# Deeper software pipelining of the two expert passes: down projections issued LAG experts behind the up projections, with the y copy-back and residual steps rescheduled

A Trainium2 kernel in raw Bass, reviewed for correctness before it was run.

## The reference

~~~python
import numpy as np
import jax
import jax.numpy as jnp
def _softmax(x, axis=-1):
    return jax.nn.softmax(x, axis=axis)
def _gelu(x):
    return jax.nn.gelu(x, approximate=True)
def _silu(x):
    return jax.nn.silu(x)
def _sigmoid(x):
    return jax.nn.sigmoid(x)
def _layernorm(x, axis=-1, eps=1e-05):
    m = jnp.mean(x, axis=axis, keepdims=True)
    v = jnp.var(x, axis=axis, keepdims=True)
    return (x - m) / jnp.sqrt(v + eps)
def _scatter_add(tgt, idx, src, axis=0):
    return tgt.at[idx].add(src)
def _segment_sum(src, seg, n):
    return jax.ops.segment_sum(src, seg, n)
kernel_name = 'mk_flamingo_gated_d2_seqx_r8_eb2b2c'
def setup_inputs(seed: int=0):
    np.random.seed(seed)
    _w = jnp.asarray
    def _rec_inputs():
        import jax
        import jax.numpy as jnp
        _rk = jax.random.key(seed)
        x = 7.22e-05 + 1 * jax.random.normal(jax.random.fold_in(_rk, 1), (32, 128, 128), jnp.float32)
        _lenS = 128 - jax.random.randint(jax.random.fold_in(_rk, 7), (32,), 0, max(1, 128 // 4) + 1, jnp.int32)
        _lenS2 = 77 - jax.random.randint(jax.random.fold_in(_rk, 8), (32,), 0, max(1, 77 // 4) + 1, jnp.int32)
        _ctx_1024P = jax.random.normal(jax.random.fold_in(_rk, 11), (32, 16, 128), jnp.float32)
        _ctx_1024c = jax.random.dirichlet(jax.random.fold_in(_rk, 511), 0.3 * jnp.ones((16,), jnp.float32), (32, 77))
        _ctx_1024t = jnp.einsum('bsk,bkd->bsd', _ctx_1024c, _ctx_1024P)
        _ctx_1024t = _ctx_1024t * jax.lax.rsqrt(jnp.mean(jnp.square(_ctx_1024t)) + 1e-12) * 0.953939
        ctx_1024 = 4.13588e-05 + 0.999923 * (_ctx_1024t + 0.3 * jax.random.normal(jax.random.fold_in(_rk, 611), (32, 77, 128), jnp.float32))
        _validS = jnp.arange(128)[None, :] < _lenS[:, None]
        _validS2 = jnp.arange(77)[None, :] < _lenS2[:, None]
        _causal = jnp.tril(jnp.ones((128, 128), dtype=bool))
        mask_SxS2_bk1 = jnp.broadcast_to(_validS2[0:1, :], (128, 77))
        _g = jax.random.normal(jax.random.fold_in(_rk, 9001), (2, 2), jnp.float32)
        _g = jnp.sign(_g) * jnp.maximum(jnp.abs(_g), 1.0) + (_g == 0) * 1.0
        g_xattn = _g[0]
        g_ffn = _g[1]
        return (x, ctx_1024, mask_SxS2_bk1, g_xattn, g_ffn)
    x, ctx_1024, mask_SxS2_bk1, g_xattn, g_ffn = _rec_inputs()
    def _L0_xattn_setup():
        import jax, jax.numpy as jnp
        import numpy as np
        INPUT_DIM = 128
        OUTPUT_DIM = 128
        B, LQ, LKV = (4, 256, 256)
        SCALE = float(np.sqrt(INPUT_DIM))
        key = jax.random.key(seed)
        k1, k2, k3, k4, k5 = jax.random.split(key, 5)
        s = 1.0 / np.sqrt(INPUT_DIM)
        return {'x1': jax.random.normal(k1, (B, LQ, INPUT_DIM), dtype=jnp.float32), 'x2': jax.random.normal(k2, (B, LKV, INPUT_DIM), dtype=jnp.float32), 'w_q': jax.random.normal(k3, (OUTPUT_DIM, INPUT_DIM), dtype=jnp.float32) * s, 'w_k': jax.random.normal(k4, (OUTPUT_DIM, INPUT_DIM), dtype=jnp.float32) * s, 'w_v': jax.random.normal(k5, (OUTPUT_DIM, INPUT_DIM), dtype=jnp.float32) * s}
    _L0_xattn_all = _L0_xattn_setup()
    _L0_xattn_in = {k: v for k, v in _L0_xattn_all.items() if k in ('w_q', 'w_k', 'w_v')}
    del _L0_xattn_all
    def _L0_ffn_setup():
        import jax, jax.numpy as jnp
        import numpy as np
        E = 8
        D = 128
        H = 256
        TOP_K = 2
        key = jax.random.key(seed)
        k_x, k_g, k_w1, k_w2 = jax.random.split(key, 4)
        B, S = (4, 256)
        inp = {'input': jax.random.normal(k_x, (B, S, D), dtype=jnp.float32), 'Wg': jax.random.normal(k_g, (D, E), dtype=jnp.float32) * 0.02, 'W1': jax.random.normal(k_w1, (E, D, H), dtype=jnp.float32) * 0.02, 'b1': jnp.zeros((E, H), dtype=jnp.float32), 'W2': jax.random.normal(k_w2, (E, H, D), dtype=jnp.float32) * 0.02, 'b2': jnp.zeros((E, D), dtype=jnp.float32)}
        return inp
    _L0_ffn_all = _L0_ffn_setup()
    _L0_ffn_in = {k: v for k, v in _L0_ffn_all.items() if k in ('Wg', 'W1', 'b1', 'W2', 'b2')}
    del _L0_ffn_all
    def _L1_xattn_setup():
        import jax, jax.numpy as jnp
        import numpy as np
        import math
        D_MODEL = 128
        NUM_HEADS = 16
        D_K = D_MODEL // NUM_HEADS
        B, S = (4, 256)
        key = jax.random.key(seed)
        ks = jax.random.split(key, 12)
        q = jax.random.normal(ks[0], (B, S, D_MODEL), dtype=jnp.float32)
        k = jax.random.normal(ks[1], (B, S, D_MODEL), dtype=jnp.float32)
        v = jax.random.normal(ks[2], (B, S, D_MODEL), dtype=jnp.float32)
        mask = jnp.triu(jnp.ones((S, S), dtype=bool), k=1)
        limit = math.sqrt(6.0 / (D_MODEL + D_MODEL))
        def xavier(kk):
            return jax.random.uniform(kk, (D_MODEL, D_MODEL), jnp.float32, -limit, limit)
        blim = 1.0 / math.sqrt(D_MODEL)
        def bias(kk):
            return jax.random.uniform(kk, (D_MODEL,), jnp.float32, -blim, blim)
        return {'q': q, 'k': k, 'v': v, 'mask': mask, 'wq': xavier(ks[3]), 'bq': bias(ks[4]), 'wk': xavier(ks[5]), 'bk': bias(ks[6]), 'wv': xavier(ks[7]), 'bv': bias(ks[8]), 'wo': xavier(ks[9]), 'bo': bias(ks[10])}
    _L1_xattn_all = _L1_xattn_setup()
    _L1_xattn_in = {k: v for k, v in _L1_xattn_all.items() if k in ('wq', 'bq', 'wk', 'bk', 'wv', 'bv', 'wo', 'bo')}
    del _L1_xattn_all
    def _L1_ffn_setup():
        import jax, jax.numpy as jnp
        import numpy as np
        TOP_K = 2
        ROUTE_SCALE = 1.0
        EPS = 1e-20
        B, S, D = (2, 64, 128)
        E = 8
        F = 96
        FS = 96 * 1
        key = jax.random.key(seed)
        ks = jax.random.split(key, 9)
        s = 0.02
        return {'hidden_states': jax.random.normal(ks[0], (B, S, D), dtype=jnp.float32), 'W_gate_router': jax.random.normal(ks[1], (D, E), dtype=jnp.float32) * s, 'expert_bias': jnp.zeros((E,), dtype=jnp.float32), 'Wg': jax.random.normal(ks[2], (E, D, F), dtype=jnp.float32) * s, 'Wu': jax.random.normal(ks[3], (E, D, F), dtype=jnp.float32) * s, 'Wd': jax.random.normal(ks[4], (E, F, D), dtype=jnp.float32) * s, 'Wg_s': jax.random.normal(ks[5], (D, FS), dtype=jnp.float32) * s, 'Wu_s': jax.random.normal(ks[6], (D, FS), dtype=jnp.float32) * s, 'Wd_s': jax.random.normal(ks[7], (FS, D), dtype=jnp.float32) * s}
    _L1_ffn_all = _L1_ffn_setup()
    _L1_ffn_in = {k: v for k, v in _L1_ffn_all.items() if k in ('W_gate_router', 'expert_bias', 'Wg', 'Wu', 'Wd', 'Wg_s', 'Wu_s', 'Wd_s')}
    del _L1_ffn_all
    return {'x': x, 'ctx_1024': ctx_1024, 'mask_SxS2_bk1': mask_SxS2_bk1, 'g_xattn': g_xattn, 'g_ffn': g_ffn, 'L0_xattn_w_q': _L0_xattn_in['w_q'], 'L0_xattn_w_k': _L0_xattn_in['w_k'], 'L0_xattn_w_v': _L0_xattn_in['w_v'], 'L0_ffn_Wg': _L0_ffn_in['Wg'], 'L0_ffn_W1': _L0_ffn_in['W1'], 'L0_ffn_b1': _L0_ffn_in['b1'], 'L0_ffn_W2': _L0_ffn_in['W2'], 'L0_ffn_b2': _L0_ffn_in['b2'], 'L1_xattn_wq': _L1_xattn_in['wq'], 'L1_xattn_bq': _L1_xattn_in['bq'], 'L1_xattn_wk': _L1_xattn_in['wk'], 'L1_xattn_bk': _L1_xattn_in['bk'], 'L1_xattn_wv': _L1_xattn_in['wv'], 'L1_xattn_bv': _L1_xattn_in['bv'], 'L1_xattn_wo': _L1_xattn_in['wo'], 'L1_xattn_bo': _L1_xattn_in['bo'], 'L1_ffn_W_gate_router': _L1_ffn_in['W_gate_router'], 'L1_ffn_expert_bias': _L1_ffn_in['expert_bias'], 'L1_ffn_Wg': _L1_ffn_in['Wg'], 'L1_ffn_Wu': _L1_ffn_in['Wu'], 'L1_ffn_Wd': _L1_ffn_in['Wd'], 'L1_ffn_Wg_s': _L1_ffn_in['Wg_s'], 'L1_ffn_Wu_s': _L1_ffn_in['Wu_s'], 'L1_ffn_Wd_s': _L1_ffn_in['Wd_s']}
def reference(x, ctx_1024, mask_SxS2_bk1, g_xattn, g_ffn, L0_xattn_w_q, L0_xattn_w_k, L0_xattn_w_v, L0_ffn_Wg, L0_ffn_W1, L0_ffn_b1, L0_ffn_W2, L0_ffn_b2, L1_xattn_wq, L1_xattn_bq, L1_xattn_wk, L1_xattn_bk, L1_xattn_wv, L1_xattn_bv, L1_xattn_wo, L1_xattn_bo, L1_ffn_W_gate_router, L1_ffn_expert_bias, L1_ffn_Wg, L1_ffn_Wu, L1_ffn_Wd, L1_ffn_Wg_s, L1_ffn_Wu_s, L1_ffn_Wd_s):
    import jax
    import jax.numpy as jnp
    def _L0_xattn_ref(x1, x2, w_q, w_k, w_v):
        import jax, jax.numpy as jnp
        import numpy as np
        INPUT_DIM = 128
        OUTPUT_DIM = 128
        B, LQ, LKV = (4, 256, 256)
        SCALE = float(np.sqrt(INPUT_DIM))
        q = jnp.einsum('bsi,oi->bso', x1, w_q)
        k = jnp.einsum('bti,oi->bto', x2, w_k)
        v = jnp.einsum('bti,oi->bto', x2, w_v)
        scores = jnp.einsum('bsd,btd->bst', q, k) / SCALE
        attn = jax.nn.softmax(scores, axis=-1)
        out = jnp.einsum('bst,btd->bsd', attn, v)
        return out
    def _L0_ffn_ref(input, Wg, W1, b1, W2, b2):
        import jax, jax.numpy as jnp
        import numpy as np
        E = 8
        D = 128
        H = 256
        TOP_K = 2
        logits = jnp.einsum('bsd,de->bse', input, Wg)
        probs = jax.nn.softmax(logits, axis=-1)
        top_vals, top_idx = jax.lax.top_k(probs, TOP_K)
        top_vals = top_vals / jnp.sum(top_vals, axis=-1, keepdims=True)
        onehot = jax.nn.one_hot(top_idx, E, dtype=input.dtype)
        mask = jnp.sum(onehot, axis=2)
        scores = jnp.sum(onehot * top_vals[..., None], axis=2)
        xm = input[None] * jnp.moveaxis(mask, -1, 0)[..., None]
        h = jnp.einsum('ebsd,edh->ebsh', xm, W1) + b1[:, None, None, :]
        h = jax.nn.relu(h)
        y = jnp.einsum('ebsh,ehd->ebsd', h, W2) + b2[:, None, None, :]
        out = jnp.sum(y * jnp.moveaxis(scores, -1, 0)[..., None], axis=0)
        return out
    def _L1_xattn_ref(q, k, v, mask, wq, bq, wk, bk, wv, bv, wo, bo):
        import jax, jax.numpy as jnp
        import numpy as np
        import math
        D_MODEL = 128
        NUM_HEADS = 16
        D_K = D_MODEL // NUM_HEADS
        B, S = (4, 256)
        b = q.shape[0]
        def proj(x, w, bb):
            return (jnp.einsum('bsd,ed->bse', x, w) + bb).reshape(b, -1, NUM_HEADS, D_K).transpose(0, 2, 1, 3)
        qh = proj(q, wq, bq)
        kh = proj(k, wk, bk)
        vh = proj(v, wv, bv)
        scores = jnp.einsum('bhqd,bhkd->bhqk', qh, kh) / math.sqrt(D_K)
        scores = jnp.where(mask, jnp.float32(-1000000000.0), scores)
        probs = jax.nn.softmax(scores, axis=-1)
        out = jnp.einsum('bhqk,bhkd->bhqd', probs, vh)
        out = out.transpose(0, 2, 1, 3).reshape(b, -1, D_MODEL)
        return jnp.einsum('bsd,ed->bse', out, wo) + bo
    def _L1_ffn_ref(hidden_states, W_gate_router, expert_bias, Wg, Wu, Wd, Wg_s, Wu_s, Wd_s):
        import jax, jax.numpy as jnp
        import numpy as np
        TOP_K = 2
        ROUTE_SCALE = 1.0
        EPS = 1e-20
        B, S, D = (2, 64, 128)
        E = 8
        F = 96
        FS = 96 * 1
        b, s, d = hidden_states.shape
        x = hidden_states.reshape(-1, d)
        T = x.shape[0]
        logits = x @ W_gate_router
        scores = jax.nn.sigmoid(logits.astype(jnp.float32))
        _, sel = jax.lax.top_k(scores + expert_bias, TOP_K)
        top_scores = jnp.take_along_axis(scores, sel, axis=1)
        top_scores = top_scores / (top_scores.sum(-1, keepdims=True) + EPS)
        top_scores = top_scores * ROUTE_SCALE
        shared = jax.nn.silu(x @ Wg_s) * (x @ Wu_s) @ Wd_s
        tok = jnp.repeat(jnp.arange(T), TOP_K)
        exp = sel.reshape(-1)
        w = top_scores.reshape(-1)
        xr = x[tok]
        h = jax.nn.silu(jnp.einsum('nd,edf->enf', xr, Wg)) * jnp.einsum('nd,edf->enf', xr, Wu)
        out_all = jnp.einsum('enf,efd->end', h, Wd)
        routed = out_all[exp, jnp.arange(exp.shape[0])]
        routed = (routed.astype(jnp.float32) * w[:, None]).astype(hidden_states.dtype)
        out = shared.at[tok].add(routed)
        return out.reshape(b, s, d)
    x = x + jnp.tanh(g_xattn[0]) * _L0_xattn_ref(_layernorm(x, axis=-1), ctx_1024, L0_xattn_w_q, L0_xattn_w_k, L0_xattn_w_v)
    x = x + jnp.tanh(g_ffn[0]) * _L0_ffn_ref(_layernorm(x, axis=-1), L0_ffn_Wg, L0_ffn_W1, L0_ffn_b1, L0_ffn_W2, L0_ffn_b2)
    x = x + jnp.tanh(g_xattn[1]) * _L1_xattn_ref(_layernorm(x, axis=-1), ctx_1024, ctx_1024, mask_SxS2_bk1, L1_xattn_wq, L1_xattn_bq, L1_xattn_wk, L1_xattn_bk, L1_xattn_wv, L1_xattn_bv, L1_xattn_wo, L1_xattn_bo)
    x = x + jnp.tanh(g_ffn[1]) * _L1_ffn_ref(_layernorm(x, axis=-1), L1_ffn_W_gate_router, L1_ffn_expert_bias, L1_ffn_Wg, L1_ffn_Wu, L1_ffn_Wd, L1_ffn_Wg_s, L1_ffn_Wu_s, L1_ffn_Wd_s)
    return x
_drawn_inputs = setup_inputs
def setup_inputs(seed=0):
    import zlib
    import numpy as np
    out = dict(_drawn_inputs(seed))
    spreads = {'g_ffn': (-1.0, 0.6),
     'L0_ffn_b1': (0.0, 0.8),
     'L0_ffn_b2': (0.0, 0.1),
     'L1_ffn_expert_bias': (0.0, 0.8)}
    factors = {'L0_ffn_W1': 3.059,
     'L1_xattn_bq': 4.397,
     'L1_xattn_bk': 8.0,
     'L1_ffn_W_gate_router': 8.0,
     'L1_ffn_Wg': 8.0,
     'L1_ffn_Wu': 8.0,
     'L1_ffn_Wd': 8.0,
     'L1_ffn_Wg_s': 8.0,
     'L1_ffn_Wu_s': 8.0,
     'L1_ffn_Wd_s': 8.0}
    for name, (base, spread) in spreads.items():
        noise = np.random.default_rng([zlib.crc32(name.encode()), seed]).standard_normal(out[name].shape)
        drawn = base * np.exp(spread * noise) if base else spread * noise
        out[name] = jnp.asarray(drawn.astype(out[name].dtype))
    for name, factor in factors.items():
        out[name] = (out[name] * factor).astype(out[name].dtype)
    return out
~~~

## The kernel before

This version passed the check below.

Parts that the change does not touch are left out, as marked.

~~~python
from contextlib import ExitStack
import concourse.bass as bass
from concourse import mybir
F32 = mybir.dt.float32
F32R = mybir.dt.float32r
BF16 = mybir.dt.bfloat16
F16 = mybir.dt.float16
U8 = mybir.dt.uint8
ALU = mybir.AluOpType
ACT = mybir.ActivationFunctionType
AX = mybir.AxisListType
P = 128
D = 128
NB = 32
TG = 4
NG = NB // TG
GT = TG * P
S2 = 77
SK = 78
GK = TG * SK
E = 8
HC = 2
F1 = 96
FC = 7
NH = 16
DH = 8
HQ = 4
NC4 = NH // HQ
VW = 10
EPS = 1e-5
EPS_ROUTE = 1e-20
MASK_FILL = -998244352.0
TAKEN = -3.0e38
HALF_RANGE = 10.397207708399179
class Group:
    def __init__(self, i, c):
        self.i, self.c, self.parity = i, c, c % 2
    def at(self, n, k):
        return n * self.c + k if self.i is None else self.i * (2 * n) + (n * self.c + k)
    def pair(self, n, k):
        return n * (self.c // 2) + k if self.i is None else self.i * n + (n * (self.c // 2) + k)
    def tiles(self):
        return bass.ds(self.at(TG, 0), TG)
    def tile(self, t):
        return bass.ds(self.at(TG, t), 1)
    def cols(self, n):
        return bass.ds(self.at(n, 0), n)
def pipeline(eng, step):
    step(Group(None, 0), None, None)
    step(Group(None, 1), Group(None, 0), None)
    with eng.Fori(0, (NG - 2) // 2) as i:
        step(Group(i, 2), Group(i, 1), Group(i, 0))
        step(Group(i, 3), Group(i, 2), Group(i, 1))
    step(None, Group(None, NG - 1), Group(None, NG - 2))
    step(None, None, Group(None, NG - 1))
class Link:
    def __init__(self, eng, sem, g, n):
        self.eng, self.sem, self.g, self.n, self.k = eng, sem, g, n, 0
    def __call__(self, ins, wait=None):
        self.k += 1
        assert self.k <= self.n, "more links than n"
        ins.then_inc(self.sem, 1)
        if wait:
            wait(self.eng, self.sem, self.g.at(self.n, self.k))
        else:
            self.eng.wait_ge(self.sem, self.g.at(self.n, self.k))
    def end(self):
        assert self.k == self.n, (self.k, self.n)
WIDTH = dict(wg0=P, b2=P, sel0=E * P, w1=E * HC * P, w2=E * HC * P, wq=NC4 * P, wg1=P, sel1=FC * P,
             wgu=2 * FC * P, wd=FC * P)
WCOL, NW = {}, 0
for _name, _w in WIDTH.items():
    WCOL[_name] = (NW, NW + _w)
    NW += _w
WPIECE = NW // NG
assert WPIECE * NG == NW and WCOL["wg0"][1] <= WPIECE
def flamingo_kernel(nc, x, ctxT, mask, gates, ident_in, part_in, rank_in, weights, wq0, wk0, wv0T,
# ... lines 78 to 80 left out
    def sb(name, shape, dt=F32):
        return scope[0].enter_context(nc.sbuf_tensor(name, shape, dt))
    def new_scope():
        if scope[0] is not ctx:
            scope[0].close()
        scope[0] = ExitStack()
    def sem(name):
        return ctx.enter_context(nc.semaphore(name))
    with ctx:
        psum = ctx.enter_context(nc.psum_tensor("psum", [P, 8, 512], F32))
# ... lines 91 to 114 left out
        def wpart(name):
            c0, c1 = WCOL[name]
            return w_hi[:, c0:c1], w_lo[:, c0:c1]
        (wg0h, wg0l), (wg1h, wg1l) = wpart("wg0"), wpart("wg1")
        (w1h, w1l), (w2h, w2l), (wqh, wql) = wpart("w1"), wpart("w2"), wpart("wq")
        (wguh, wgul), (wdh, wdl), (b2h, b2l) = wpart("wgu"), wpart("wd"), wpart("b2")
        sel0 = wpart("sel0")[0].rearrange("p (e c) -> p e c", e=E)
        sel1 = wpart("sel1")[0].rearrange("p (e c) -> p e c", e=FC)
        wk1 = sb("wk1", [P, NC4 * P])
        bq1 = sb("bq1", [P, NC4])
# ... lines 125 to 172 left out
        def wait_apart(eng, s, value):
            eng.wait_ge(s, value)
            if isinstance(value, int):
                return
            if isinstance(eng, bass.BassVectorEngine):
                eng.memset(spare_v[:], 0.0)
            else:
                eng.tensor_tensor(spare_q[:], half_neg[0:1, 0:1], half_neg[0:1, 0:1], ALU.add)
        class LayerNorm:
# ... lines 182 to 191 left out
            def dve_stats(self, v, g):
# ... lines 193 to 195 left out
                for t in range(TG):
                    ins = v.bn_stats(st[:, p, t, :], x_all[:, g.tile(t), :])
# ... lines 198 to 208 left out
            def dve_norm(self, v, g):
# ... lines 210 to 212 left out
                for t in range(TG):
                    ins = v.tensor_scalar(xo[:, p, t, :], x_all[:, g.tile(t), :], m[:, p, t, 0:1],
                                          rs[:, p, t:t + 1], ALU.subtract, ALU.mult)
                ins.then_inc(self.xn_ready, 1)
            def pe_transpose(self, pe, g):
                xo = self.bufs[4]
                pe.wait_ge(self.xn_ready, g.at(1, 1))
# ... lines 220 to 222 left out
            def act_high(self, a, g):
                a.wait_ge(self.t_ready, g.at(1, 1))
                if self.split:
                    o = xh[:, g.cols(1), :]
                    a.activation(o, self.bank.rearrange("p (a c) -> p a c", a=1), ACT.Copy).then_inc(self.hi_done, 1)
                else:
                    a.activation(self.dst[:, g.parity, :], self.bank, ACT.Copy).then_inc(self.hi_done, 1)
            def dve_low(self, v, g):
# ... lines 231 to 233 left out
        class RouterLogits:
# ... lines 235 to 247 left out
            def act_copy(self, a, g):
                a.wait_ge(self.lt_ready, g.at(1, 1))
                a.activation(lt_s[:, g.parity, :], self.lt_bank, ACT.Copy).then_inc(self.lt_copied, 1)
            def pe_transpose(self, pe, g):
                pe.wait_ge(self.lt_copied, g.at(1, 1))
                for t in range(TG):
# ... lines 254 to 260 left out
        def product3(pe, o, wh, wl, h, l, start=True, stop=True):
            pe.matmul(o, wh, h, start=start, stop=False)
            pe.matmul(o, wh, l, start=False, stop=False)
            return pe.matmul(o, wl, h, start=False, stop=stop)
        def sp_setup(sp):
            xv = x.rearrange("b p d -> p b d")
# ... lines 267 to 322 left out
        A = with_a
# ... lines 324 to 353 left out
        def pe_a(pe):
            def step(a, m, t):
                if m:
                    p = m.parity
                    pe.wait_ge(ln0.hi_done, m.at(1, 1))
                    pe.wait_ge(a_k_done, m.at(1, 1))
                    if not (m.i is None and m.c == 0):
                        pe.wait_ge(a_sub, m.at(1, 0))
                    for b in range(TG):
# ... lines 363 to 365 left out
                if a:
                    p = a.parity
                    first = a.i is None and a.c == 0
                    pe.wait_ge(a_ctx[p], a.pair(16, 16))
                    if not first:
                        pe.wait_ge(a_k_done, a.at(1, 0))
                        pe.wait_ge(a_v_done, a.at(1, 0))
# ... lines 373 to 377 left out
                    ins.then_inc(a_v_ready, 1)
                    ln0.pe_transpose(pe, a)
                if m:
                    p = m.parity
                    pe.wait_ge(a_exp, m.at(1, 1))
                    if not (m.i is None and m.c == 0):
                        pe.wait_ge(a_pt_done, m.at(1, 0))
                    for b in range(TG):
                        ins = pe.transpose(bank[4][0:S2, b * P:(b + 1) * P], A["pr"][:, p, b, :], ident[:])
                    ins.then_inc(a_pt_ready, 1)
                if t:
                    ln1.pe_transpose(pe, t)
                if m:
                    p = m.parity
                    pe.wait_ge(a_pt_done, m.at(1, 1))
                    pe.wait_ge(a_v_done, m.at(1, 1))
                    if not (m.i is None and m.c == 0):
                        pe.wait_ge(a_res, m.at(1, 0))
                    for b in range(TG):
# ... lines 397 to 399 left out
                if t:
                    pe.wait_ge(s_split, t.at(1, 1))
                    lg0.pe_product(pe, t)
                    lg0.pe_transpose(pe, t)
            pipeline(pe, step)
        pe_parts.append(pe_a)
# ... lines 406 to 426 left out
        def dve_a(v):
# ... lines 428 to 430 left out
            def step(a, m, t):
                if t:
                    p = t.parity
                    v.wait_ge(a_o_ready, t.at(1, 1))
                    for b in range(TG):
                        ins = v.scalar_tensor_tensor(
                            out=x_all[:, t.tile(b), :], in0=bank[5][:, b * P:(b + 1) * P].rearrange("p (a c) -> p a c", a=1),
                            scalar=A["rg"][:, p, b:b + 1], in1=x_all[:, t.tile(b), :], op0=ALU.mult, op1=ALU.add)
# ... lines 439 to 453 left out
                if a:
                    if not (a.i is None and a.c < 2):
                        v.wait_ge(ln0.t_ready, a.at(1, -1))
                    ln0.dve_norm(v, a)
# ... lines 458 to 472 left out
        def dve_route(v, layer, base, exp_base, rt, r1):
# ... lines 474 to 478 left out
            def bc(t):
                return t[:].unsqueeze(2).broadcast_to([P, NB, E])
            rankb = rank[:].unsqueeze(1).broadcast_to([P, NB, E])
            def pick(values, best, onehot):
# ... lines 483 to 487 left out
            if layer == 0:
                values = logits[:]
            else:
                v.wait_ge(s_re, exp_base + 1)
                link(v.tensor_scalar(rt["tmp"][:], rt["wt"][:], 1.0, None, ALU.add))
# ... lines 493 to 500 left out
            if layer == 0:
# ... lines 502 to 509 left out
                link(v.tensor_tensor(rt["wt"][:], rt["pick"][:], rt["tmp"][:], ALU.add))
            else:
                link(v.tensor_tensor(rt["pick"][:], rt["first"][:], rt["second"][:], ALU.add))
                link(v.tensor_tensor(rt["tmp"][:], rt["pick"][:], rt["sig"][:], ALU.mult))
# ... lines 514 to 519 left out
            link(v.tensor_copy(sc_h[:], rt["pick"][:]))
            v.tensor_tensor(sc_l[:], rt["pick"][:], sc_h[:].bitcast(F32), ALU.subtract).then_inc(s_route, 1)
            v.wait_ge(s_route, 1 + layer)
            return k[0]
        links_used, rt_b = [0], rt
        def dve_route0(v):
            v.wait_ge(lg0.lg_copied, NG)
            links_used[0] = dve_route(v, 0, 0, 0, rt_b, r1)
        dve_parts.append(dve_route0)
        def act_route0(a):
            a.wait_ge(s_ract, 1)
            a.activation(r1["e"][:], r1["d"][:], ACT.Exp, bias=zero_col[:, 0:1]).then_inc(s_re, 1)
        act_parts.append(act_route0)
        B = dict(hr=sb("b_hr", [P, 2, HC, GT]), hs=sb("b_hs", [P, 2, HC, GT]),
                 hh=sb("b_hh", [P, 2, HC, GT], F32R), hl=sb("b_hl", [P, 2, HC, GT], F32R),
                 y=sb("b_y", [P, 2, GT]))
        class ExpertPass:
            def __init__(self, name, n, y):
                self.n, self.y = n, y
                self.ss_ready = sem(f"{name}_weights_placed")
                self.ss_chain = sem(f"{name}_weights_chain")
                self.st_ready = sem(f"{name}_weights_transposed")
                self.st_done = sem(f"{name}_weights_copied")
                self.z_ready = sem(f"{name}_hidden_ready")
                self.z_read = sem(f"{name}_hidden_read")
                self.bc_ready = sem(f"{name}_spread_ready")
                self.scaled = sem(f"{name}_hidden_scaled")
                self.hi_done = sem(f"{name}_hidden_high")
                self.lo_done = sem(f"{name}_hidden_low")
                self.used = sem(f"{name}_hidden_used")
                self.y_done = sem(f"{name}_y_copied")
                self.yt_ready = sem(f"{name}_y_transposed")
                self.res = sem(f"{name}_residual_done")
            def first(self, g):
                return g.i is None and g.c == 0
            def before(self, eng, s, g, k, back):
                if g.i is None and self.n * g.c + k - back < 0:
                    return
                eng.wait_ge(s, g.at(self.n, k - back + 1))
            def prev(self, m, t, k):
                return (m, k - 1) if k else (t, self.n - 1)
            def dve_place(self, v, a):
                p = a.parity
                if not (a.i is None and a.c < 2):
                    v.wait_ge(self.st_ready, a.at(1, -1))
                v.tensor_copy(ss[:, p, :, 0:E], sc_h[:, a.tiles(), :].bitcast(F32))
                v.tensor_copy(ss[:, p, :, 32:32 + E], sc_l[:, a.tiles(), :].bitcast(F32)).then_inc(self.ss_ready, 1)
            def pe_place(self, pe, a, misc):
                pe.wait_ge(self.ss_ready, a.at(1, 1))
                for b in range(TG):
                    ins = pe.transpose(misc[:, b * P:(b + 1) * P], ss[:, a.parity, b, :], ident[:])
                ins.then_inc(self.st_ready, 1)
            def act_place(self, a_, a, misc):
                a_.wait_ge(self.st_ready, a.at(1, 1))
                a_.activation(st[:, a.parity, :], misc, ACT.Copy).then_inc(self.st_done, 1)
            def act_high(self, a_, g, k):
                self.before(a_, self.scaled, g, k, 0)
                self.before(a_, self.used, g, k, 2)
                q = (self.n * g.c + k) % 2
                a_.activation(*self.high(q), ACT.Copy).then_inc(self.hi_done, 1)
            def dve_low(self, v, g, k):
                self.before(v, self.hi_done, g, k, 0)
                q = (self.n * g.c + k) % 2
                o, i0, i1 = self.low(q)
                v.tensor_tensor(o, i0, i1, ALU.subtract).then_inc(self.lo_done, 1)
            def act_y(self, a_, t, ybank):
                a_.wait_ge(self.used, t.at(self.n, self.n))
                a_.activation(self.y[:, t.parity, :], ybank, ACT.Copy).then_inc(self.y_done, 1)
            def pe_y(self, pe, t, misc):
                pe.wait_ge(self.y_done, t.at(1, 1))
                for b in range(TG):
                    ins = pe.transpose(misc[:, b * P:(b + 1) * P], self.y[:, t.parity, b * P:(b + 1) * P], ident[:])
                ins.then_inc(self.yt_ready, 1)
            def dve_residual(self, v, t, misc):
                v.wait_ge(self.yt_ready, t.at(1, 1))
                xt = x_all[:, t.tiles(), :]
                v.tensor_tensor(xt, misc.rearrange("p (b c) -> p b c", b=TG), xt, ALU.add).then_inc(self.res, 1)
                wait_apart(v, self.res, t.at(1, 1))
        Z, SBC, Y, MISC = [bank[0:2], bank[2:4]], [bank[4], bank[5]], bank[6], bank[7]
        xb = ExpertPass("b", E, B["y"])
        Bb = B
        xb.high = lambda q: (Bb["hh"][:, q, :, :], Bb["hs"][:, q, :, :])
        xb.low = lambda q: (Bb["hl"][:, q, :, :], Bb["hs"][:, q, :, :], Bb["hh"][:, q, :, :].bitcast(F32))
        ln2 = LayerNorm("b_ln", MISC, (stats, mv, vpe, rstd, xn))
        def w1s(w, e, c):
            return w[:, (e * HC + c) * P:(e * HC + c + 1) * P]
        def pe_b(pe):
            pe.wait_ge(s_split, NG)
            pe.wait_ge(ln1.lo_done, NG)
            def up(g, e):
                q = e % 2
                h, l = xh[:, g.cols(1), :], xl[:, g.cols(1), :]
                xb.before(pe, xb.z_read, g, e, 2)
                for c in range(HC):
                    o = Z[q][c].rearrange("p (a c) -> p a c", a=1)
                    ins = product3(pe, o, w1s(w1h, e, c), w1s(w1l, e, c), h, l)
                ins.then_inc(xb.z_ready, 1)
                if e == 0:
                    pe.wait_ge(xb.st_done, g.at(1, 1))
                xb.before(pe, xb.scaled, g, e, 2)
                pe.matmul(SBC[q], sel0[:, e, :], st[:, g.parity, :], start=True, stop=True).then_inc(xb.bc_ready, 1)
            def down(g, e):
                q = e % 2
                if e == 0:
                    if not xb.first(g):
                        pe.wait_ge(xb.y_done, g.at(1, 0))
                    pe.matmul(Y, b2h, st[:, g.parity, :], start=True, stop=False)
                    pe.matmul(Y, b2l, st[:, g.parity, :], start=False, stop=False)
                xb.before(pe, xb.lo_done, g, e, 0)
                for c in range(HC):
                    ins = product3(pe, Y, w1s(w2h, e, c), w1s(w2l, e, c), Bb["hh"][:, q, c, :], Bb["hl"][:, q, c, :],
                                   start=False, stop=(e == E - 1 and c == HC - 1))
                ins.then_inc(xb.used, 1)
            def place(a):
                xb.pe_place(pe, a, MISC)
            def y_back(a, t):
                if a:
                    pe.wait_ge(xb.st_done, a.at(1, 1))
                elif not xb.first(t):
                    pe.wait_ge(ln2.lo_done, t.at(1, 0))
                xb.pe_y(pe, t, MISC)
            def step(a, m, t):
                if m:
                    up(m, 0)
                if t:
                    down(t, E - 1)
                if m:
                    for e in range(1, E):
                        up(m, e)
                        down(m, e - 1)
                        if e == 1 and a:
                            place(a)
                        if e == 3 and t:
                            y_back(a, t)
                        if e == 6 and t:
                            ln2.pe_transpose(pe, t)
                else:
                    if a:
                        place(a)
                    if t:
                        y_back(a, t)
                        ln2.pe_transpose(pe, t)
            pipeline(pe, step)
        pe_parts.append(pe_b)
        def act_b(a_):
            def relu(g, e):
                q = e % 2
                xb.before(a_, xb.z_ready, g, e, 0)
                xb.before(a_, xb.scaled, g, e, 2)
                for c in range(HC):
                    ins = a_.activation(Bb["hr"][:, q, c, :], Z[q][c], ACT.Relu, bias=b1s[:, e, c:c + 1])
                ins.then_inc(xb.z_read, 1)
            def step(a, m, t):
                if m:
                    for e in range(E):
                        relu(m, e)
                        g, k = xb.prev(m, t, e)
                        if g:
                            xb.act_high(a_, g, k)
                        if e == 1 and t:
                            xb.act_y(a_, t, Y)
                        if e == 2 and a:
                            xb.act_place(a_, a, MISC)
                        if e == 7 and t:
                            ln2.act_high(a_, t)
                else:
                    if t:
                        xb.act_high(a_, t, E - 1)
                        xb.act_y(a_, t, Y)
                    if a:
                        xb.act_place(a_, a, MISC)
                    if t:
                        ln2.act_high(a_, t)
            pipeline(a_, step)
        act_parts.append(act_b)
        def dve_b(v):
            v.memset(ss[:], 0.0).then_inc(xb.ss_chain, 1)
            v.wait_ge(xb.ss_chain, 1)
            def scale(g, e):
                q = e % 2
                xb.before(v, xb.z_read, g, e, 0)
                xb.before(v, xb.bc_ready, g, e, 0)
                xb.before(v, xb.hi_done, g, e, 2)
                v.tensor_tensor(Bb["hs"][:, q, :, :], Bb["hr"][:, q, :, :],
                                SBC[q].unsqueeze(1).broadcast_to([P, HC, GT]), ALU.mult).then_inc(xb.scaled, 1)
            def low(g, k):
                xb.before(v, xb.used, g, k, 2)
                xb.dve_low(v, g, k)
            def step(a, m, t):
                if m:
                    for e in range(E):
                        scale(m, e)
                        g, k = xb.prev(m, t, e)
                        if g:
                            low(g, k)
                        if e == 0 and a:
                            xb.dve_place(v, a)
                        if e == 4 and t:
                            xb.dve_residual(v, t, MISC)
                            ln2.dve_stats(v, t)
                        if e == 5 and t:
                            ln2.dve_norm(v, t)
                        if e == 7 and t:
                            ln2.dve_low(v, t)
                else:
                    if a:
                        xb.dve_place(v, a)
                    if t:
                        low(t, E - 1)
                        xb.dve_residual(v, t, MISC)
                        ln2.dve_stats(v, t)
                        ln2.dve_norm(v, t)
                        ln2.dve_low(v, t)
            pipeline(v, step)
        dve_parts.append(dve_b)
        def pool_b(q):
            def step(a, m, t):
                if t:
                    ln2.pool_rstd(q, t)
            pipeline(q, step)
        pool_parts.append(pool_b)
        new_scope()
        NU = 9
        NQ = TG * NC4
        NHALF = NQ // 2
        w1_0, w1_1 = WCOL["w1"][0], WCOL["w2"][1]
        qs = w_hi[:, w1_0:w1_1].rearrange("p (a c t) -> p a c t", a=2, c=NC4)
        ks = w_lo[:, w1_0:w1_0 + 2 * NC4 * GK].rearrange("p (a c b k) -> p a c b k", a=2, c=NC4, b=TG)
        kb = sb("c_kb", [P, 2, NC4, HQ, SK], F32R)
        lowpart = sb("c_lowpart", [P, 2, GT], F32R)
        v3 = sb("c_v3", [S2, 2, TG, NH, 3, VW], BF16)
        vf = sb("c_vf", [S2, TG * D])
        vr = sb("c_vr", [S2, TG * D])
        vr2 = sb("c_vr2", [S2, TG * D])
        mx1 = sb("c_mx", [P, 2, 2 * HQ])
        sm1 = sb("c_sm", [P, 2, 2 * HQ, S2])
        pf1 = sb("c_pf", [P, 2, 2 * HQ, S2])
        ph = sb("c_ph", [S2, 2, HQ * P], F16)
        pl_ = sb("c_pl", [S2, 2, HQ * P], F16)
        o10 = sb("c_o10", [P, NH, VW])
# ... lines 760 to 772 left out
        MU = [bank[5], bank[7]]
        ln3 = LayerNorm("c_ln", M1, (stats, mv, vpe, rstd, xn))
        lg1 = RouterLogits("c_router", ln3, wg1h, wg1l, M1, M1)
        def before(eng, s, n, g, k, back=0, wait=None):
            if g.i is None and n * g.c + k - back < 0:
                return
            if wait:
                wait(eng, s, g.at(n, k - back + 1))
            else:
                eng.wait_ge(s, g.at(n, k - back + 1))
        def lagged(m, t, k):
            return (m, k) if k >= 0 else (t, NQ + k)
        def sp_c(sp):
            for g in range(NG):
                if g < 2:
                    sp.wait_ge(a_v_ready, NG)
                else:
                    sp.wait_ge(u_ready, NU * (g - 1))
                sp.dma_start(ctxg[:, g % 2, :], ctxT[:, g * GK:(g + 1) * GK]).then_inc(c_ctx[g % 2], 16)
        sp_parts.append(sp_c)
        def pe_c(pe):
            def prepare(a, u):
# ... lines 795 to 801 left out
                elif u < 2 * NC4:
# ... lines 803 to 805 left out
                    ins = pe.matmul(o[:, 0:GK], wk1[:, c * P:(c + 1) * P], ctxg[:, p, :], start=True, stop=True)
                else:
                    for b in range(TG):
                        ins = pe.matmul(o[0:S2, b * D:(b + 1) * D], ctxg[:, p, b * SK:b * SK + S2], wv1[:],
# ... lines 810 to 859 left out
            def step(a, m, t):
                for i in range(NQ):
# ... lines 862 to 875 left out
                    if t and i == 12:
                        ln3.pe_transpose(pe, t)
                    if t and i == 13:
                        lg1.pe_product(pe, t)
                    if t and i == 15:
                        lg1.pe_transpose(pe, t)
            pe.wait_ge(ln2.lo_done, NG)
            pipeline(pe, step)
        pe_parts.append(pe_c)
        def act_c(a_):
            def prepare(a, u):
                o = MU[(NU * a.c + u) % 2]
                k, c, w = (0, u, GT) if u < NC4 else (1, u - NC4, GK)
                before(a_, u_ready, NU, a, u)
                blo = (bqlo, bklo)[k]
# ... lines 891 to 919 left out
        def dve_c(v):
            def prepare(a, u):
# ... lines 922 to 928 left out
                elif u < 2 * NC4:
                    c = u - NC4
                    before(v, u_act, NU - 1, a, u)
                    v.scalar_tensor_tensor(out=ks[:, p, c, :, :].rearrange("p b k -> p (b k)"), in0=o[:, 0:GK],
                                           scalar=bk1[:, c:c + 1], in1=lp[:, 0:GK],
                                           op0=ALU.add, op1=ALU.subtract).then_inc(u_read, 1)
                else:
                    before(v, u_ready, NU, a, u)
                    before(v, v_split, 1, a, 0, 1)
# ... lines 938 to 991 left out
        def pool_c(q_):
            q_.wait_ge(ln2.lo_done, NG)
            q_.memset(kb[:].bitcast(F32), 0.0).then_inc(kb_zero, 1)
            q_.memset(v3[:], 0.0).then_inc(kb_zero, 1)
# ... lines 996 to 998 left out
            def split_values(a):
# ... lines 1000 to 1002 left out
                def heads(t):
                    return t[:].rearrange("p (b h d) -> p b h d", b=TG, h=NH)
                def split(s):
                    return v3[:, p, :, :, s, 0:DH]
                before(q_, pv_used, NQ, a, NQ - 1, 2 * NQ, wait_apart)
                link(q_.tensor_copy(split(0), heads(vf)))
# ... lines 1009 to 1035 left out
        B = dict(hr=sb("d_hr", [P, 2, HC, GT]), hs=sb("d_hs", [P, 2, 1, GT]),
                 hh=sb("d_hh", [P, 2, 1, GT], F32R), hl=sb("d_hl", [P, 2, 1, GT], F32R),
                 y=sb("d_y", [P, 2, GT]))
        xd = ExpertPass("d", FC, B["y"])
        sg = B["hr"]
        d_silu, d_mul = sem("d_silu_done"), sem("d_product_done")
        xd.high = lambda q: (B["hh"][:, q, 0, :], B["hs"][:, q, 0, :])
        xd.low = lambda q: (B["hl"][:, q, 0, :], B["hs"][:, q, 0, :], B["hh"][:, q, 0, :].bitcast(F32))
        def act_route1(a):
            a.wait_ge(lg1.lg_copied, NG)
            a.activation(rt["wt"][:], logits[:], ACT.Exp, bias=zero_col[:, 0:1], scale=-1.0).then_inc(s_re, 1)
        act_parts.append(act_route1)
        def dve_route1(v):
            dve_route(v, 1, links_used[0], 1, rt, r1)
        dve_parts.append(dve_route1)
        def gus(w, k, c):
            return w[:, (k * FC + c) * P:(k * FC + c + 1) * P]
        def pe_d(pe):
            pe.wait_ge(ln3.lo_done, NG)
            def up(g, e):
                q = (FC * g.c + e) % 2
                h, l = xh[:, g.cols(1), :], xl[:, g.cols(1), :]
                xd.before(pe, d_mul, g, e, 2)
                for k in range(2):
                    o = Z[q][k].rearrange("p (a c) -> p a c", a=1)
                    ins = product3(pe, o, gus(wguh, k, e), gus(wgul, k, e), h, l)
                ins.then_inc(xd.z_ready, 1)
                if e == 0:
                    pe.wait_ge(xd.st_done, g.at(1, 1))
                xd.before(pe, xd.scaled, g, e, 2)
                pe.matmul(SBC[q], sel1[:, e, :], st[:, g.parity, :], start=True, stop=True).then_inc(xd.bc_ready, 1)
            def down(g, e):
                q = (FC * g.c + e) % 2
                if e == 0 and not xd.first(g):
                    pe.wait_ge(xd.y_done, g.at(1, 0))
                xd.before(pe, xd.lo_done, g, e, 0)
                product3(pe, Y, wdh[:, e * P:(e + 1) * P], wdl[:, e * P:(e + 1) * P], B["hh"][:, q, 0, :],
                         B["hl"][:, q, 0, :], start=(e == 0), stop=(e == FC - 1)).then_inc(xd.used, 1)
            def place(a):
                xd.pe_place(pe, a, MISC)
            def y_back(a, t):
                if a:
                    pe.wait_ge(xd.st_done, a.at(1, 1))
                elif not xd.first(t):
                    pe.wait_ge(xd.res, t.at(1, 0))
                xd.pe_y(pe, t, MISC)
            def step(a, m, t):
                if m:
                    up(m, 0)
                if t:
                    down(t, FC - 1)
                if m:
                    for e in range(1, FC):
                        up(m, e)
                        down(m, e - 1)
                        if e == 1 and a:
                            place(a)
                        if e == 4 and t:
                            y_back(a, t)
                else:
                    if a:
                        place(a)
                    if t:
                        y_back(a, t)
            pipeline(pe, step)
        pe_parts.append(pe_d)
        def act_d(a_):
            def silu(g, e):
                q = (FC * g.c + e) % 2
                xd.before(a_, xd.z_ready, g, e, 0)
                xd.before(a_, d_mul, g, e, 2)
                a_.activation(sg[:, q, 0, :], Z[q][0], ACT.Silu).then_inc(d_silu, 1)
            def step(a, m, t):
                if m:
                    for e in range(FC):
                        silu(m, e)
                        g, k = xd.prev(m, t, e)
                        if g:
                            xd.act_high(a_, g, k)
                        if e == 1 and t:
                            xd.act_y(a_, t, Y)
                        if e == 2 and a:
                            xd.act_place(a_, a, MISC)
                else:
                    if t:
                        xd.act_high(a_, t, FC - 1)
                        xd.act_y(a_, t, Y)
                    if a:
                        xd.act_place(a_, a, MISC)
            pipeline(a_, step)
        act_parts.append(act_d)
        def dve_d(v):
            v.tensor_copy(sg_gate_h[:], tg[:, 3:4]).then_inc(xd.ss_chain, 1)
            v.wait_ge(xd.ss_chain, 1)
            v.tensor_tensor(sg_gate_l[:], tg[:, 3:4], sg_gate_h[:].bitcast(F32), ALU.subtract).then_inc(xd.ss_chain, 1)
            v.wait_ge(xd.ss_chain, 2)
            v.tensor_copy(ss[:, :, :, E:E + 1].rearrange("p a b c -> p (a b) c"),
                          sg_gate_h[:].bitcast(F32).unsqueeze(1).broadcast_to([P, 2 * TG, 1]))
            v.tensor_copy(ss[:, :, :, 32 + E:33 + E].rearrange("p a b c -> p (a b) c"),
                          sg_gate_l[:].bitcast(F32).unsqueeze(1).broadcast_to([P, 2 * TG, 1]))
            def mul(g, e):
                q = (FC * g.c + e) % 2
                xd.before(v, d_silu, g, e, 0)
                v.tensor_tensor(sg[:, q, 1, :], sg[:, q, 0, :], Z[q][1], ALU.mult).then_inc(d_mul, 1)
            def scale(g, e):
                q = (FC * g.c + e) % 2
                xd.before(v, d_mul, g, e, 0)
                xd.before(v, xd.bc_ready, g, e, 0)
                xd.before(v, xd.hi_done, g, e, 2)
                v.tensor_tensor(B["hs"][:, q, 0, :], sg[:, q, 1, :], SBC[q], ALU.mult).then_inc(xd.scaled, 1)
            def low(g, k):
                xd.before(v, xd.used, g, k, 2)
                xd.dve_low(v, g, k)
            def step(a, m, t):
                if m:
                    for e in range(FC):
                        mul(m, e)
                        g, k = xd.prev(m, t, e)
                        if g:
                            low(g, k)
                        scale(m, e)
                        if e == 0 and a:
                            xd.dve_place(v, a)
                        if e == 5 and t:
                            xd.dve_residual(v, t, MISC)
                else:
                    if a:
                        xd.dve_place(v, a)
                    if t:
                        low(t, FC - 1)
                        xd.dve_residual(v, t, MISC)
            pipeline(v, step)
        dve_parts.append(dve_d)
        def sp_d(sp):
            ov = out.rearrange("b p d -> p b d")
            with sp.Fori(0, NG // 2) as i:
                for c in range(2):
                    g = Group(i, c)
                    sp.wait_ge(xd.res, g.at(1, 1))
                    sp.dma_start(ov[:, g.tiles(), :], x_all[:, g.tiles(), :]).then_inc(s_out[c], 16)
            for c in range(2):
                sp.wait_ge(s_out[c], 16 * (NG // 2))
        sp_parts.append(sp_d)
        scope[0].close()
        @block.sync
        def _(sp):
            for f in sp_parts:
                f(sp)
        @block.gpsimd
        def _(q):
            for f in pool_parts:
                f(q)
        @block.scalar
        def _(a):
            for f in act_parts:
                f(a)
        @block.vector
        def _(v):
            for f in dve_parts:
                f(v)
        @block.tensor
        def _(pe):
            for f in pe_parts:
                f(pe)
_OUT_SHAPE = (NB, P, D)
def kernel(**inputs):
# ... lines 1202 to 1209 left out
    def stack(w):
        o = np.zeros(w.shape[:-1] + (NC4, HQ, 4, DH), np.float32)
        o[..., 0:3, :] = w.reshape(w.shape[:-1] + (NC4, HQ, 1, DH))
        return o.reshape(w.shape[:-1] + (NC4 * P,))
    def columns(v):
        return stack(v).reshape(NC4, P).T
    def side_by_side(w):
        n = -(-w.shape[0] // P)
        o = z(n * P, w.shape[1])
        o[:w.shape[0]] = w
        return o.reshape(n, P, w.shape[1]).transpose(1, 0, 2).reshape(P, -1)
    def router(w):
        o = z(D, P)
        o[:, :E] = w
        return o
    def hidden(experts, shared):
        o = z(D, FC * P)
        o[:, :E * F1] = experts.transpose(1, 0, 2).reshape(D, E * F1)
        o[:, E * F1:(E + 1) * F1] = shared
        return o
    b2 = z(P, D)
    b2[0:E] = a["L0_ffn_b2"]
# ... lines 1232 to 1240 left out
    }
    sel0, sel1 = z(P, E, P), z(P, FC, P)
    for e in range(E):
        sel0[[e, 32 + e], e, :] = 1.0
    for r in range(FC * P):
        e = r // F1
        if e <= E:
# ... lines 1248 to 1265 left out
    for name, v in arrays.items():
        v = np.ascontiguousarray(v)
        maps[f"in_{name}"] = v
        args[name] = nc.dram_tensor(f"in_{name}", v.shape, mybir.dt.from_np(v.dtype), kind="ExternalInput").ap()
    args["out"] = nc.dram_tensor("out_dram", _OUT_SHAPE, F32, kind="ExternalOutput").ap()
    flamingo_kernel(nc, **args)
    r = run_bass_kernel_spmd(nc, [maps], core_ids=[0])
    return r.results[0]["out_dram"]
~~~

## The change

The change gives the relu or silu, scale and high/low split chain on ScalarE and VectorE more time before TensorE needs its result. In both expert passes `down` now follows `up` by `LAG = 3` experts instead of one, wrapping into the previous group through `prev(m, t, e, LAG)`. The copy of `Y`, the transposes back and the residual update (in pass b also the layer-norm transpose) move later to suit. Buffers, semaphores and arithmetic are meant to stay the same.

~~~diff
--- before.py
+++ after.py
@@ -25,8 +25,9 @@
 NH = 16
 DH = 8
 HQ = 4
 NC4 = NH // HQ
+LAG = 3
 VW = 10
 EPS = 1e-5
 EPS_ROUTE = 1e-20
 MASK_FILL = -998244352.0
@@ -555,10 +556,10 @@
             def before(self, eng, s, g, k, back):
                 if g.i is None and self.n * g.c + k - back < 0:
                     return
                 eng.wait_ge(s, g.at(self.n, k - back + 1))
-            def prev(self, m, t, k):
-                return (m, k - 1) if k else (t, self.n - 1)
+            def prev(self, m, t, k, back=1):
+                return (m, k - back) if k >= back else (t, self.n + k - back)
             def dve_place(self, v, a):
                 p = a.parity
                 if not (a.i is None and a.c < 2):
                     v.wait_ge(self.st_ready, a.at(1, -1))
@@ -638,23 +639,21 @@
                 elif not xb.first(t):
                     pe.wait_ge(ln2.lo_done, t.at(1, 0))
                 xb.pe_y(pe, t, MISC)
             def step(a, m, t):
-                if m:
-                    up(m, 0)
-                if t:
-                    down(t, E - 1)
-                if m:
-                    for e in range(1, E):
+                for e in range(E if m else LAG):
+                    if m:
                         up(m, e)
-                        down(m, e - 1)
-                        if e == 1 and a:
-                            place(a)
-                        if e == 3 and t:
-                            y_back(a, t)
-                        if e == 6 and t:
-                            ln2.pe_transpose(pe, t)
-                else:
+                    g, k = xb.prev(m, t, e, LAG)
+                    if g:
+                        down(g, k)
+                    if m and e == 1 and a:
+                        place(a)
+                    if m and e == 4 and t:
+                        y_back(a, t)
+                    if m and e == 7 and t:
+                        ln2.pe_transpose(pe, t)
+                if not m:
                     if a:
                         place(a)
                     if t:
                         y_back(a, t)
@@ -671,14 +670,14 @@
                 ins.then_inc(xb.z_read, 1)
             def step(a, m, t):
                 if m:
                     for e in range(E):
+                        if e == LAG and t:
+                            xb.act_y(a_, t, Y)
                         relu(m, e)
                         g, k = xb.prev(m, t, e)
                         if g:
                             xb.act_high(a_, g, k)
-                        if e == 1 and t:
-                            xb.act_y(a_, t, Y)
                         if e == 2 and a:
                             xb.act_place(a_, a, MISC)
                         if e == 7 and t:
                             ln2.act_high(a_, t)
@@ -713,12 +712,12 @@
                         if g:
                             low(g, k)
                         if e == 0 and a:
                             xb.dve_place(v, a)
-                        if e == 4 and t:
+                        if e == 5 and t:
                             xb.dve_residual(v, t, MISC)
                             ln2.dve_stats(v, t)
-                        if e == 5 and t:
+                        if e == 6 and t:
                             ln2.dve_norm(v, t)
                         if e == 7 and t:
                             ln2.dve_low(v, t)
                 else:
@@ -1079,21 +1078,19 @@
                 elif not xd.first(t):
                     pe.wait_ge(xd.res, t.at(1, 0))
                 xd.pe_y(pe, t, MISC)
             def step(a, m, t):
-                if m:
-                    up(m, 0)
-                if t:
-                    down(t, FC - 1)
-                if m:
-                    for e in range(1, FC):
+                for e in range(FC if m else LAG):
+                    if m:
                         up(m, e)
-                        down(m, e - 1)
-                        if e == 1 and a:
-                            place(a)
-                        if e == 4 and t:
-                            y_back(a, t)
-                else:
+                    g, k = xd.prev(m, t, e, LAG)
+                    if g:
+                        down(g, k)
+                    if m and e == 1 and a:
+                        place(a)
+                    if m and e == 5 and t:
+                        y_back(a, t)
+                if not m:
                     if a:
                         place(a)
                     if t:
                         y_back(a, t)
@@ -1107,14 +1104,14 @@
                 a_.activation(sg[:, q, 0, :], Z[q][0], ACT.Silu).then_inc(d_silu, 1)
             def step(a, m, t):
                 if m:
                     for e in range(FC):
+                        if e == LAG and t:
+                            xd.act_y(a_, t, Y)
                         silu(m, e)
                         g, k = xd.prev(m, t, e)
                         if g:
                             xd.act_high(a_, g, k)
-                        if e == 1 and t:
-                            xd.act_y(a_, t, Y)
                         if e == 2 and a:
                             xd.act_place(a_, a, MISC)
                 else:
                     if t:
@@ -1155,9 +1152,9 @@
                             low(g, k)
                         scale(m, e)
                         if e == 0 and a:
                             xd.dve_place(v, a)
-                        if e == 5 and t:
+                        if e == 6 and t:
                             xd.dve_residual(v, t, MISC)
                 else:
                     if a:
                         xd.dve_place(v, a)
~~~

## The check

The check is the build for the chip, then a run in the instruction-level simulator with its race detector on. The run must end, and the outputs must be finite and agree with the reference within bounds. The ways it can end:

A. it passes
B. a data race: two accesses to the same memory (SBUF, PSUM or DRAM) that nothing orders, a PSUM bank conflict among them
C. a semaphore race: a wait that different increments can meet, or an increment or clear that is not ordered with a wait and can change what the wait sees
D. deadlock or hang: instructions wait on each other for ever, whether the build finds the cycle, the simulator stops, or the run times out
E. NaN or inf turns up in an output or on the way
F. wrong values: finite, but they differ from the reference by more than the check allows
G. a read of memory that was never written or still holds another tile's data, or an access out of bounds
H. the build refuses the kernel: no space, an operand or instruction that the hardware rules do not allow, or a check of the builder such as low-precision accumulation
I. the chip stops the program with an error

## The review, before the run

Notation: index k is an expert in the flattened (group, expert) order.

**Deadlock, pass b (highest risk).** TensorE order is now `up(k)`, `down(k-3)`, `up(k+1)`.
- `up(k)` needs `z_read(k-2)` and `scaled(k-2)`. VectorE reaches `scale(k-2)` after `low(k-4)`, which needs `used(k-6)`. TensorE has already issued `down(k-4)`, so two downs are spare.
- `down(k-3)` needs `lo_done(k-3)`. That `low` follows `scale(k-2)` and needs `used(k-5)` and `hi_done(k-3)`, and `act_high(k-3)` follows `relu(k-2)`. All of it comes from work already issued.
- With two `hh`/`hl` slots, `act_high(k)` and `low(k)` wait for `used(k-2)`. That is `down(k-2)`, issued after `up(k+1)`, and neither is needed for `up(k+1)`.

**Deadlock, pass d.** VectorE order is `mul(e)`, `low(e-1)`, `scale(e)`, which is tighter. `up(k)` needs `scaled(k-2)`, hence `low(k-3)`, hence `used(k-5)`. `down(k-4)` has been issued, so one down is spare.

**The Y hand-over (least trusted place).** `down(m,0)` now runs after `up(m,3)` and waits for `y_done` of the previous group. `act_high(m,2)` waits for `used(m,0)`, so `act_y` must precede it on ScalarE. `if e == LAG and t: xb.act_y(a_, t, Y)` stands before `relu(m,3)`, while `act_high(m,2)` follows it.
- `act_y` waits for all of t's `used`. The last is `down(t,7)`, after `up(m,2)`, whose `lo_done(t,7)` comes from VectorE at e=0.
- Earlier on ScalarE, `act_high(m,1)` needs only that same `down(t,7)`.
- Pass d is the same with `down(t,6)`. No cycle.

**MISC bank.**
- `place(a)` at e=1 waits for `ss_ready`. VectorE raises it after the previous step's `ln2.dve_low`, or after the residual in pass d.
- `y_back` at e=4 (5 in d) waits for `st_done(a)` and `y_done(t)`. Without `a` it waits for the previous group's `ln2.lo_done` or `xd.res`.
- The residual moved to e=5 (6 in d), after the transposes are issued. `dve_norm` at e=6 raises `xn_ready`; `ln2.pe_transpose` at e=7 waits for it and so follows the residual's read.
- At e=7 ScalarE runs `act_high(6)`, needing `used(4)`, before `ln2.act_high`. `down(m,4)` precedes the transpose on TensorE, so this closes.

**Other buffers.**
- `st[parity]`: `down(m,0)` reads it at e=3. The next write to that parity is one step later, after `st_ready` from transposes behind it on TensorE.
- `hr`, `hs`, `Z`, `SBC`: guarded by `scaled`, `hi_done`, `z_read` or `d_mul` at back=2, unchanged.
- `y[parity]`: `act_y(t)` follows `used(t)`, which TensorE issues after `pe_y(t-2)`.
- `xh`/`xl` of group t are rewritten only after a transpose that follows all `up(t,*)` on TensorE.

**Counts and edges.**
- A group's downs are 0..4 in its own step and 5..7 in the next: eight `used` increments, in order. Pass d has 0..3 and 4..6: seven.
- Step (G0, None, None): `prev` yields `t = None`, so no down is issued.
- Step (None, None, G7): `range(LAG)` issues exactly the last three downs, before `y_back`.
- `down(·, 0)` is never called with `t`, so a loop group with i=0 cannot miss the `first` test.
- Pass d slot parity `(FC * g.c + e) % 2` holds inside the loop, because a trip advances 14 experts.

**PSUM accumulation and numerics.** Y is alone in bank 6. The Trainium skill's PSUM page says a starting matmul clears the written bits of its whole bank, and no other group shares this bank while Y is open. Matmul order into Y is unchanged, so results should be identical.

**Phase changes.** Pass c's TensorE and GpSimd work starts after `ln2.lo_done` reaches NG, which implies every b down has finished. Output DMAs still follow `xd.res`.

**Build.** No new shapes, tiles or operands, and about the same number of waits.

Chances: A 91, B 2, C 1, D 4, E 0.3, F 1, G 0.4, H 0.2, I 0.1.

Forecast: A.

## The result

The version failed with a data race.

~~~text
RaceCondition: Single-core race (core 0)
WRITE(b_hs) without proper synchronization with prior op READ(b_hs) which is DVE instruction #338, but this WRITE is only synchronized with DVE instructions through #336.
Prior Instruction I-2195 : DVE TensorTensor wait:S[b_hidden_high]>=1 out=[dt.float32r@b_hl_set:[[2048, 128], [1, 1024]]] in=[dt.float32@b_hs_set:[[2048, 128], [1, 1024]], dt.float32@b_hh_set:[[2048, 128], [1, 1024]]] op=AluOpType.subtract  update:S[b_hidden_low]++1
Current Instruction I-2199 : DVE TensorTensor wait:S[b_hidden_high]>=1 out=[dt.float32@b_hs_set:[[2048, 128], [1, 1024]]] in=[dt.float32@b_hr_set:[[2048, 128], [1, 1024]], dt.float32@psum_set+2048:[[4096, 128], [0, 2], [1, 512]]] op=AluOpType.mult  update:S[b_hidden_scaled]++1
~~~

## The repair

A later version passed the same check. Against the failing version:

~~~diff
--- before.py
+++ after.py
@@ -692,19 +692,19 @@
             pipeline(a_, step)
         act_parts.append(act_b)
         def dve_b(v):
             v.memset(ss[:], 0.0).then_inc(xb.ss_chain, 1)
             v.wait_ge(xb.ss_chain, 1)
             def scale(g, e):
                 q = e % 2
                 xb.before(v, xb.z_read, g, e, 0)
                 xb.before(v, xb.bc_ready, g, e, 0)
-                xb.before(v, xb.hi_done, g, e, 2)
+                xb.before(v, xb.lo_done, g, e, 2)
                 v.tensor_tensor(Bb["hs"][:, q, :, :], Bb["hr"][:, q, :, :],
                                 SBC[q].unsqueeze(1).broadcast_to([P, HC, GT]), ALU.mult).then_inc(xb.scaled, 1)
             def low(g, k):
                 xb.before(v, xb.used, g, k, 2)
                 xb.dve_low(v, g, k)
             def step(a, m, t):
                 if m:
                     for e in range(E):
                         scale(m, e)
@@ -1132,19 +1132,19 @@
                           sg_gate_l[:].bitcast(F32).unsqueeze(1).broadcast_to([P, 2 * TG, 1]))
             def mul(g, e):
                 q = (FC * g.c + e) % 2
                 xd.before(v, d_silu, g, e, 0)
                 v.tensor_tensor(sg[:, q, 1, :], sg[:, q, 0, :], Z[q][1], ALU.mult).then_inc(d_mul, 1)
             def scale(g, e):
                 q = (FC * g.c + e) % 2
                 xd.before(v, d_mul, g, e, 0)
                 xd.before(v, xd.bc_ready, g, e, 0)
-                xd.before(v, xd.hi_done, g, e, 2)
+                xd.before(v, xd.lo_done, g, e, 2)
                 v.tensor_tensor(B["hs"][:, q, 0, :], sg[:, q, 1, :], SBC[q], ALU.mult).then_inc(xd.scaled, 1)
             def low(g, k):
                 xd.before(v, xd.used, g, k, 2)
                 xd.dve_low(v, g, k)
             def step(a, m, t):
                 if m:
                     for e in range(FC):
                         mul(m, e)
                         g, k = xd.prev(m, t, e)
~~~

## Which parts matter

Each of these was run through the same check:

- only the part of the repair at lines 701 to 701 (from `xb.before(v, xb.hi_done, g, e, 2)`) of the failing version: passed the check
- only the part of the repair at lines 1141 to 1141 (from `xd.before(v, xd.hi_done, g, e, 2)`) of the failing version: failed with a data race, as before

## Why

The race is on `b_hs` in pass b, between two VectorE instructions. The inner loop of `dve_b` runs `scale(m, e)` and then `low` for the previous expert, so the order is `scale(1)`, `low(0)`, `scale(2)`. `hs` has two slots, `q = e % 2`. `scale(2)` therefore overwrites the slot that `low(0)` has just read.

That slot has two readers. `act_high` copies it on ScalarE and raises `hi_done`. `dve_low` subtracts from it on VectorE and raises `lo_done`. The wait in `scale`, `xb.before(v, xb.hi_done, g, e, 2)`, names only the first. The checker does not accept program order on VectorE as completion of the second.

The unedited line was enough before because of TensorE's order. `scale(e)` also waits for `bc_ready` of e. TensorE ran `up(1)`, `down(0)`, `up(2)`, and `down(0)` waits for `lo_done` of 0. So `bc_ready` of 2 implied that `low(0)` was complete. In general `down(e-2)` preceded `up(e)`.

With `LAG = 3`, the last down before `up(e)` is `down(e-4)`. `bc_ready` of e now vouches for `low(e-4)`, not `low(e-2)`. The ScalarE paths to `scale(2)` (`z_read`, `hi_done`) lead back to `scaled` of 0 and, through `z_ready`, to the same TensorE order, so neither covers `low(0)`.

The message fits this count. Its prior instruction waits for `S[b_hidden_high]>=1`, which is `low(0)` of group 0. Its current instruction waits for the same value with back=2, which gives e=2, so it is `scale(2)` of group 0.

That step has `a` = group 1 and `t` = None. Its VectorE instructions run `scale(0)`, two `dve_place` copies, `scale(1)`, `low(0)`, `scale(2)`. If waits are not numbered and `low(0)` is #338, then `scale(1)` is #337 and the second copy is #336. That copy raises `ss_ready`, which TensorE awaits in `place(a)` between `up(1)` and `up(2)`. So `scale(2)` is ordered through #336 and no further, as the tool says.

The repair at line 701 waits for `lo_done` instead. `low(e-2)` itself waits for `hi_done` of e-2, so `lo_done` covers both readers. This is a real ordering edge and not a silencing. It adds no cycle, because `low(e-2)` is earlier on the same engine and its `used(e-4)` comes from a down already issued.

The run with only line 701 passed, and the run with only line 1141 still raced. Line 1141 is therefore not needed to pass the check. In pass d `scale(e)` also waits for `d_mul` of e, raised by `mul(e)`. That `mul` follows `low(e-2)` on VectorE, so its completion already covers the read. The wait is local to VectorE and does not depend on TensorE's lag.

The evidence does not settle how many other trips lacked the edge, since one conflict is reported. By the code, some later trips are covered by chance. For example, the residual's own `wait_apart` at e=5 orders `low(4)` before `scale(6)` when `t` exists.

## On a chip

Harm on a chip is doubtful and not shown. The Trainium skill's VectorE page measures stale data for a same-engine read after a write with no semaphore, but measures no write after a read. Its picture of the drain has the earlier instruction's last input consumed before the next one issues, though it also says some instructions start sooner.

## The review in hindsight

The step that went wrong is "`hr`, `hs`, `Z`, `SBC`: guarded by `scaled`, `hi_done`, `z_read` or `d_mul` at back=2, unchanged." It took an unchanged wait for unchanged protection and did not list the readers of `hs`. `xb.low` reads `Bb["hs"]` on VectorE and raises `lo_done`. No wait in `scale` names that semaphore.

The needed facts about TensorE's order were already in the review. It wrote the TensorE order as `up(k)`, `down(k-3)`, `up(k+1)`, and noted that `down(k-4)` is already issued when `up(k)` comes. It used this only to count slack against deadlock, "so two downs are spare". The same slack means that `bc_ready` of k says nothing about `low(k-2)`.

Asking what `scale(2)` knows about `low(0)`, one instruction before it on VectorE, would have found the gap. The same question in pass d would have closed through the `d_mul` wait. The deadlock and count checks are consistent with the repaired run, which kept the new schedule and passed. A data race was given 2 percent.

## What to carry to other kernels

When a change delays a consumer in a software pipeline, go through the waits it left alone. For each buffer slot list every reader, those on the writer's own engine included, and find the semaphore that proves each read complete. A wait naming one reader may have been enough only because another engine's order implied the rest. Program order on one engine did not satisfy this race detector, while a wait on a later instruction of the same engine did.
